# Rescheduling the Vector engine's attention tiles: MLP evacuations, softmax denominator and a tile-boundary wait, with the layer-norm affine step moved by one unit

A Trainium2 kernel in raw Bass, reviewed for correctness before it was run.

## The reference

~~~python
import numpy as np
import jax
import jax.numpy as jnp
def _softmax(x, axis=-1):
    return jax.nn.softmax(x, axis=axis)
def _gelu(x):
    return jax.nn.gelu(x, approximate=True)
def _silu(x):
    return jax.nn.silu(x)
def _sigmoid(x):
    return jax.nn.sigmoid(x)
def _layernorm(x, axis=-1, eps=1e-05):
    m = jnp.mean(x, axis=axis, keepdims=True)
    v = jnp.var(x, axis=axis, keepdims=True)
    return (x - m) / jnp.sqrt(v + eps)
def _scatter_add(tgt, idx, src, axis=0):
    return tgt.at[idx].add(src)
def _segment_sum(src, seg, n):
    return jax.ops.segment_sum(src, seg, n)
kernel_name = 'mk_conv_seq_d2_conv_nchw192_r2_618e9b'
def setup_inputs(seed: int=0):
    np.random.seed(seed)
    _w = jnp.asarray
    def _rec_inputs():
        import jax
        import jax.numpy as jnp
        _gk = jax.random.key(seed)
        x = -0.0005963 + 1.001 * jax.random.normal(jax.random.fold_in(_gk, 1), (4, 96, 32, 32), jnp.float32)
        return x
    x = _rec_inputs()
    def _L0_conv_setup():
        import jax, jax.numpy as jnp
        import numpy as np
        D_MODEL = 96
        D_STATE = 16
        D_CONV = 4
        EXPAND = 2
        D_INNER = EXPAND * D_MODEL
        DT_RANK = (D_MODEL + 15) // 16
        B_SZ, H_IMG, W_IMG = (4, 32, 32)
        LN_EPS = 1e-05
        def _mamba(x, W_in, conv_w, conv_b, W_xproj, W_dt, b_dt, A_log, D, W_out):
            Bb, L, _ = x.shape
            xz = x @ W_in
            xr, z = jnp.split(xz, 2, axis=-1)
            xc = jnp.transpose(xr, (0, 2, 1))
            xc = jax.lax.conv_general_dilated(xc, conv_w[:, None, :], (1,), [(D_CONV - 1, 0)], dimension_numbers=('NCH', 'OIH', 'NCH'), feature_group_count=D_INNER)
            xr = jax.nn.silu(jnp.transpose(xc + conv_b[None, :, None], (0, 2, 1)))
            dbl = xr @ W_xproj
            dt = jax.nn.softplus(dbl[..., :DT_RANK] @ W_dt + b_dt)
            Bm = dbl[..., DT_RANK:DT_RANK + D_STATE]
            Cm = dbl[..., DT_RANK + D_STATE:]
            A = -jnp.exp(A_log)
            def step(h, inp):
                dt_t, B_t, C_t, x_t = inp
                h = jnp.exp(dt_t[:, :, None] * A) * h + (dt_t * x_t)[:, :, None] * B_t[:, None, :]
                y_t = jnp.einsum('ben,bn->be', h, C_t)
                return (h, y_t)
            h0 = jnp.zeros((Bb, D_INNER, D_STATE), x.dtype)
            xs = (dt.transpose(1, 0, 2), Bm.transpose(1, 0, 2), Cm.transpose(1, 0, 2), xr.transpose(1, 0, 2))
            _, ys = jax.lax.scan(step, h0, xs)
            y = ys.transpose(1, 0, 2) + xr * D
            y = y * jax.nn.silu(z)
            return y @ W_out
        key = jax.random.key(seed)
        ks = jax.random.split(key, 8)
        s = lambda k, shape, sc: jax.random.normal(k, shape, jnp.float32) * sc
        dt_bias = float(np.log(np.expm1(0.01)))
        return {'x': jax.random.normal(ks[0], (B_SZ, D_MODEL, H_IMG, W_IMG), jnp.float32), 'gamma': jnp.ones((D_MODEL,), jnp.float32), 'beta': jnp.zeros((D_MODEL,), jnp.float32), 'W_in': s(ks[1], (D_MODEL, 2 * D_INNER), 0.05), 'conv_w': s(ks[2], (D_INNER, D_CONV), 0.3), 'conv_b': jnp.zeros((D_INNER,), jnp.float32), 'W_xproj': s(ks[3], (D_INNER, DT_RANK + 2 * D_STATE), 0.05), 'W_dt': s(ks[4], (DT_RANK, D_INNER), 0.1), 'b_dt': jnp.full((D_INNER,), dt_bias, jnp.float32), 'A_log': jnp.log(jnp.tile(jnp.arange(1, D_STATE + 1, dtype=jnp.float32), (D_INNER, 1))), 'D': jnp.ones((D_INNER,), jnp.float32), 'W_out': s(ks[5], (D_INNER, D_MODEL), 0.05)}
    _L0_conv_all = _L0_conv_setup()
    _L0_conv_in = {k: v for k, v in _L0_conv_all.items() if k in ('gamma', 'beta', 'W_in', 'conv_w', 'conv_b', 'W_xproj', 'W_dt', 'b_dt', 'A_log', 'D', 'W_out')}
    del _L0_conv_all
    def _L1_conv_setup():
        import jax, jax.numpy as jnp
        import numpy as np
        DIM = 96
        HEADS = 6
        HD = DIM // HEADS
        WIN = 7
        K = WIN * WIN
        B, H, W = (4, 56, 56)
        EPS = 1e-05
        PAD = WIN // 2
        def _conv1x1(x, w, b):
            return jnp.einsum('bchw,oc->bohw', x, w) + b[None, :, None, None]
        key = jax.random.key(seed)
        ks = jax.random.split(key, 8)
        def n(k, shape, scale=0.02):
            return jax.random.normal(k, shape, dtype=jnp.float32) * scale
        return {'x': jax.random.normal(ks[0], (B, DIM, H, W), dtype=jnp.float32), 'bn_gamma': jnp.ones((DIM,), jnp.float32), 'bn_beta': jnp.zeros((DIM,), jnp.float32), 'qkv_w': n(ks[1], (3 * DIM, DIM)), 'qkv_b': jnp.zeros((3 * DIM,), jnp.float32), 'dm_w': n(ks[2], (K, 2 * HD, WIN, WIN)), 'dm_b': jnp.zeros((K,), jnp.float32), 'rel_bias': n(ks[3], (K, HEADS)), 'proj_w': n(ks[4], (DIM, DIM)), 'proj_b': jnp.zeros((DIM,), jnp.float32), 'c1_w': n(ks[5], (4 * DIM, DIM)), 'c1_b': jnp.zeros((4 * DIM,), jnp.float32), 'c2_w': n(ks[6], (DIM, 4 * DIM)), 'c2_b': jnp.zeros((DIM,), jnp.float32)}
    _L1_conv_all = _L1_conv_setup()
    _L1_conv_in = {k: v for k, v in _L1_conv_all.items() if k in ('bn_gamma', 'bn_beta', 'qkv_w', 'qkv_b', 'dm_w', 'dm_b', 'rel_bias', 'proj_w', 'proj_b', 'c1_w', 'c1_b', 'c2_w', 'c2_b')}
    del _L1_conv_all
    return {'x': x, 'L0_conv_gamma': _L0_conv_in['gamma'], 'L0_conv_beta': _L0_conv_in['beta'], 'L0_conv_W_in': _L0_conv_in['W_in'], 'L0_conv_conv_w': _L0_conv_in['conv_w'], 'L0_conv_conv_b': _L0_conv_in['conv_b'], 'L0_conv_W_xproj': _L0_conv_in['W_xproj'], 'L0_conv_W_dt': _L0_conv_in['W_dt'], 'L0_conv_b_dt': _L0_conv_in['b_dt'], 'L0_conv_A_log': _L0_conv_in['A_log'], 'L0_conv_D': _L0_conv_in['D'], 'L0_conv_W_out': _L0_conv_in['W_out'], 'L1_conv_bn_gamma': _L1_conv_in['bn_gamma'], 'L1_conv_bn_beta': _L1_conv_in['bn_beta'], 'L1_conv_qkv_w': _L1_conv_in['qkv_w'], 'L1_conv_qkv_b': _L1_conv_in['qkv_b'], 'L1_conv_dm_w': _L1_conv_in['dm_w'], 'L1_conv_dm_b': _L1_conv_in['dm_b'], 'L1_conv_rel_bias': _L1_conv_in['rel_bias'], 'L1_conv_proj_w': _L1_conv_in['proj_w'], 'L1_conv_proj_b': _L1_conv_in['proj_b'], 'L1_conv_c1_w': _L1_conv_in['c1_w'], 'L1_conv_c1_b': _L1_conv_in['c1_b'], 'L1_conv_c2_w': _L1_conv_in['c2_w'], 'L1_conv_c2_b': _L1_conv_in['c2_b']}
def reference(x, L0_conv_gamma, L0_conv_beta, L0_conv_W_in, L0_conv_conv_w, L0_conv_conv_b, L0_conv_W_xproj, L0_conv_W_dt, L0_conv_b_dt, L0_conv_A_log, L0_conv_D, L0_conv_W_out, L1_conv_bn_gamma, L1_conv_bn_beta, L1_conv_qkv_w, L1_conv_qkv_b, L1_conv_dm_w, L1_conv_dm_b, L1_conv_rel_bias, L1_conv_proj_w, L1_conv_proj_b, L1_conv_c1_w, L1_conv_c1_b, L1_conv_c2_w, L1_conv_c2_b):
    import jax
    import jax.numpy as jnp
    def _L0_conv_ref(x, gamma, beta, W_in, conv_w, conv_b, W_xproj, W_dt, b_dt, A_log, D, W_out):
        import jax, jax.numpy as jnp
        import numpy as np
        D_MODEL = 96
        D_STATE = 16
        D_CONV = 4
        EXPAND = 2
        D_INNER = EXPAND * D_MODEL
        DT_RANK = (D_MODEL + 15) // 16
        B_SZ, H_IMG, W_IMG = (4, 32, 32)
        LN_EPS = 1e-05
        def _mamba(x, W_in, conv_w, conv_b, W_xproj, W_dt, b_dt, A_log, D, W_out):
            Bb, L, _ = x.shape
            xz = x @ W_in
            xr, z = jnp.split(xz, 2, axis=-1)
            xc = jnp.transpose(xr, (0, 2, 1))
            xc = jax.lax.conv_general_dilated(xc, conv_w[:, None, :], (1,), [(D_CONV - 1, 0)], dimension_numbers=('NCH', 'OIH', 'NCH'), feature_group_count=D_INNER)
            xr = jax.nn.silu(jnp.transpose(xc + conv_b[None, :, None], (0, 2, 1)))
            dbl = xr @ W_xproj
            dt = jax.nn.softplus(dbl[..., :DT_RANK] @ W_dt + b_dt)
            Bm = dbl[..., DT_RANK:DT_RANK + D_STATE]
            Cm = dbl[..., DT_RANK + D_STATE:]
            A = -jnp.exp(A_log)
            def step(h, inp):
                dt_t, B_t, C_t, x_t = inp
                h = jnp.exp(dt_t[:, :, None] * A) * h + (dt_t * x_t)[:, :, None] * B_t[:, None, :]
                y_t = jnp.einsum('ben,bn->be', h, C_t)
                return (h, y_t)
            h0 = jnp.zeros((Bb, D_INNER, D_STATE), x.dtype)
            xs = (dt.transpose(1, 0, 2), Bm.transpose(1, 0, 2), Cm.transpose(1, 0, 2), xr.transpose(1, 0, 2))
            _, ys = jax.lax.scan(step, h0, xs)
            y = ys.transpose(1, 0, 2) + xr * D
            y = y * jax.nn.silu(z)
            return y @ W_out
        Bb, C, Hh, Ww = x.shape
        x_flat = x.reshape(Bb, C, Hh * Ww).transpose(0, 2, 1)
        mu = x_flat.mean(-1, keepdims=True)
        var = ((x_flat - mu) ** 2).mean(-1, keepdims=True)
        x_norm = (x_flat - mu) * jax.lax.rsqrt(var + LN_EPS) * gamma + beta
        x_in = jnp.concatenate([x_norm, x_norm[:, ::-1]], axis=0)
        out2 = _mamba(x_in, W_in, conv_w, conv_b, W_xproj, W_dt, b_dt, A_log, D, W_out)
        out_fwd, out_rev = (out2[:Bb], out2[Bb:, ::-1])
        out = (out_fwd + out_rev) * 0.5 + x_flat
        return out.transpose(0, 2, 1).reshape(Bb, C, Hh, Ww)
    def _L1_conv_ref(x, bn_gamma, bn_beta, qkv_w, qkv_b, dm_w, dm_b, rel_bias, proj_w, proj_b, c1_w, c1_b, c2_w, c2_b):
        import jax, jax.numpy as jnp
        import numpy as np
        DIM = 96
        HEADS = 6
        HD = DIM // HEADS
        WIN = 7
        K = WIN * WIN
        B, H, W = (4, 56, 56)
        EPS = 1e-05
        PAD = WIN // 2
        def _conv1x1(x, w, b):
            return jnp.einsum('bchw,oc->bohw', x, w) + b[None, :, None, None]
        Bx, C, Hx, Wx = x.shape
        shortcut = x
        mean = jnp.mean(x, axis=(0, 2, 3), keepdims=True)
        var = jnp.var(x, axis=(0, 2, 3), keepdims=True)
        xn = (x - mean) * jax.lax.rsqrt(var + EPS)
        xn = xn * bn_gamma[None, :, None, None] + bn_beta[None, :, None, None]
        qkv = _conv1x1(xn, qkv_w, qkv_b).reshape(Bx, 3, HEADS, HD, Hx, Wx)
        q, k, v = (qkv[:, 0], qkv[:, 1], qkv[:, 2])
        scale = HD ** (-0.5)
        qk = jnp.concatenate([(q * scale).reshape(Bx * HEADS, HD, Hx, Wx), k.reshape(Bx * HEADS, HD, Hx, Wx)], axis=1)
        attn = jax.lax.conv_general_dilated(qk, dm_w, (1, 1), [(PAD, PAD), (PAD, PAD)], dimension_numbers=('NCHW', 'OIHW', 'NCHW')) + dm_b[None, :, None, None]
        attn = attn.reshape(Bx, HEADS, K, Hx, Wx)
        attn = attn + rel_bias.T[None, :, :, None, None]
        attn = jax.nn.softmax(attn, axis=2)
        patches = jax.lax.conv_general_dilated_patches(v.reshape(Bx * HEADS, HD, Hx, Wx), (WIN, WIN), (1, 1), [(PAD, PAD), (PAD, PAD)], dimension_numbers=('NCHW', 'OIHW', 'NCHW'))
        patches = patches.reshape(Bx, HEADS, HD, K, Hx, Wx)
        out = jnp.einsum('bnckhw,bnkhw->bnchw', patches, attn).reshape(Bx, C, Hx, Wx)
        out = _conv1x1(out, proj_w, proj_b)
        x1 = shortcut + out
        h = _conv1x1(x1, c1_w, c1_b)
        h = jax.nn.gelu(h, approximate=False)
        h = _conv1x1(h, c2_w, c2_b)
        return x1 + h
    def _gn(v, G=32, eps=1e-05):
        B_, C_, H_, W_ = v.shape
        g = v.reshape(B_, G, C_ // G, H_, W_)
        m = jnp.mean(g, axis=(2, 3, 4), keepdims=True)
        s = jnp.var(g, axis=(2, 3, 4), keepdims=True)
        return ((g - m) / jnp.sqrt(s + eps)).reshape(v.shape)
    def _ln_c(v, eps=1e-06):
        m = jnp.mean(v, axis=1, keepdims=True)
        s = jnp.var(v, axis=1, keepdims=True)
        return (v - m) / jnp.sqrt(s + eps)
    def _ln_t(v, eps=1e-05):
        m = jnp.mean(v, axis=-1, keepdims=True)
        s = jnp.var(v, axis=-1, keepdims=True)
        return (v - m) / jnp.sqrt(s + eps)
    def _to_tokens(v):
        B_, C_, H_, W_ = v.shape
        return v.reshape(B_, C_, H_ * W_).transpose(0, 2, 1)
    def _from_tokens(t, like):
        B_, C_, H_, W_ = like.shape
        return t.transpose(0, 2, 1).reshape(B_, C_, H_, W_)
    x = _L0_conv_ref(x, L0_conv_gamma, L0_conv_beta, L0_conv_W_in, L0_conv_conv_w, L0_conv_conv_b, L0_conv_W_xproj, L0_conv_W_dt, L0_conv_b_dt, L0_conv_A_log, L0_conv_D, L0_conv_W_out)
    x = _L1_conv_ref(x, L1_conv_bn_gamma, L1_conv_bn_beta, L1_conv_qkv_w, L1_conv_qkv_b, L1_conv_dm_w, L1_conv_dm_b, L1_conv_rel_bias, L1_conv_proj_w, L1_conv_proj_b, L1_conv_c1_w, L1_conv_c1_b, L1_conv_c2_w, L1_conv_c2_b)
    return x
_drawn_inputs = setup_inputs
def setup_inputs(seed=0):
    import zlib
    import numpy as np
    out = dict(_drawn_inputs(seed))
    spreads = {'L0_conv_gamma': (1.0, 0.6),
     'L0_conv_beta': (0.0, 0.8),
     'L0_conv_conv_b': (0.0, 0.8),
     'L0_conv_b_dt': (-4.600165843963623, 0.6),
     'L0_conv_D': (1.0, 0.6),
     'L1_conv_bn_gamma': (1.0, 0.6),
     'L1_conv_bn_beta': (0.0, 0.8),
     'L1_conv_qkv_b': (0.0, 0.412),
     'L1_conv_dm_b': (0.0, 0.8),
     'L1_conv_proj_b': (0.0, 0.401),
     'L1_conv_c1_b': (0.0, 1.308),
     'L1_conv_c2_b': (0.0, 0.316)}
    factors = {'L0_conv_W_xproj': 8.0,
     'L0_conv_W_dt': 8.0,
     'L0_conv_A_log': 8.0,
     'L1_conv_qkv_w': 8.0,
     'L1_conv_dm_w': 8.0,
     'L1_conv_rel_bias': 41.604,
     'L1_conv_proj_w': 3.295}
    for name, (base, spread) in spreads.items():
        noise = np.random.default_rng([zlib.crc32(name.encode()), seed]).standard_normal(out[name].shape)
        drawn = base * np.exp(spread * noise) if base else spread * noise
        out[name] = jnp.asarray(drawn.astype(out[name].dtype))
    for name, factor in factors.items():
        out[name] = (out[name] * factor).astype(out[name].dtype)
    return out
~~~

## The kernel before

This version passed the check below.

Parts that the change does not touch are left out, as marked.

~~~python
from contextlib import ExitStack
import concourse.bass as bass
from concourse import mybir
import numpy as np
F32 = mybir.dt.float32
BF16 = mybir.dt.bfloat16
ALU = mybir.AluOpType
ACT = mybir.ActivationFunctionType
AX = mybir.AxisListType
B, C, H, W = 4, 96, 32, 32
L = H * W
HALF = L // 2
E_IN, N_ST, RANK, TAPS = 192, 16, 6, 4
PAD = TAPS - 1
E_LO, E_HI = 128, E_IN - 128
PAIR_ROWS = E_HI
LN_EPS = 1e-5
A_RING, H_RING, HC_RING, C_RING, SUM_LAG = 4, 4, 4, 4, 3
ROWS = 3 * 2 * N_ST + RANK
LOADS = [4, 7, 12, 8]
HEADS, HD, WIN = 6, 16, 7
K2 = WIN * WIN
R = WIN // 2
HP = H + 2 * R
IMAGES = B * HEADS
PAIRS = IMAGES // 2
TILES = IMAGES // 4
X4_ROWS = H + 3
DX_ORDER = (R, 0, 1, 2, 4, 5, 6)
X4_RING = 6
G_BANKS = 2
BN_EPS = 1e-5
BN_VAR, BN_DONE = 3, 9
L1_LOADS = 12
DVE_ROWS = (4, 4, 4, 4, 4, 4)
DVE_MLP = {(4, WIN): ((0, 0),), (4, WIN + 1): ((0, 8),), (5, 0): ((1, 0),), (5, 2): ((1, 8),), (5, 3): ((2, 0),),
           (5, WIN): ((2, 8),)}
LAST_TILE = [(HEADS * b + HEADS - 1) // 4 for b in range(B)]
def scan_order(ap, direction):
    return ap if direction == 0 else ap[:, ::-1]
def cols(th, n=HALF):
    return slice(th * n, (th + 1) * n)
TILE_ORDER = [("L", 0, 0), ("L", 1, 0), ("H", 0, 0), ("L", 0, 1), ("L", 1, 1), ("H", 0, 1),
              ("L", 2, 0), ("H", 1, 0), ("L", 3, 0), ("L", 2, 1), ("H", 1, 1), ("L", 3, 1)]
N_TILES = len(TILE_ORDER)
UNITS = N_TILES * N_ST
XR_SLOT = (0, 1, 2, 3, 0, 4, 1, 2, 3, 4, 0, 1)
XR_TILES = 5
XR_BEFORE = {4: 0, 6: 1, 7: 2, 8: 3, 9: 5, 10: 4, 11: 6}
SKIP_UNIT = 2
STEPS = {"conv": TAPS, "xp": 2, "out": 2}
FIRST = [("cen", 0), ("var", 0), ("cen", 1), ("var", 1), ("conv", 0), ("conv", 2), ("xp", 0, 0), ("dt", 0),
         ("conv", 1)]
PLAN = [
    (0, "xp", 1, 0, 0), (2, "xp", 1, 0, 1), (5, "dt", 1, 0), (6, "dt", 1, 1), (7, "conv", 3, 0), (11, "conv", 3, 1),
    (15, "conv", 5, 0), (19, "dt", 2, 0), (20, "dt", 2, 1), (20, "conv", 5, 1), (25, "xp", 0, 1, 0),
    (27, "xp", 0, 1, 1), (29, "conv", 4, 0), (33, "dt", 3, 0), (34, "dt", 3, 1), (35, "conv", 4, 1),
    (40, "xp", 1, 1, 0), (42, "xp", 1, 1, 1), (44, "z", 0, 0), (45, "z", 0, 1), (46, "cen", 2, 0), (47, "cen", 2, 1),
    (49, "var", 2, 0), (50, "var", 2, 1), (51, "dt", 4, 0), (52, "dt", 4, 1), (53, "cen", 3, 0), (54, "cen", 3, 1),
    (56, "var", 3, 0), (57, "var", 3, 1), (58, "conv", 6, 0), (62, "conv", 6, 1), (66, "dt", 5, 0), (67, "dt", 5, 1),
    (68, "conv", 7, 0), (72, "conv", 7, 1), (76, "z", 1, 0), (77, "z", 1, 1),
    (79, "xp", 2, 0, 0), (81, "xp", 2, 0, 1), (84, "dt", 6, 0), (85, "dt", 6, 1),
    (86, "z", 2, 0), (87, "z", 2, 1), (88, "conv", 8, 0), (92, "conv", 8, 1), (97, "xp", 3, 0, 0), (99, "xp", 3, 0, 1),
    (101, "dt", 7, 0), (102, "dt", 7, 1), (103, "out", 0, 0), (104, "out", 0, 1), (106, "out", 1, 0),
    (107, "out", 1, 1), (109, "conv", 9, 0), (113, "dt", 8, 0),
    (114, "dt", 8, 1), (115, "conv", 9, 1), (119, "conv", 10, 0), (123, "conv", 10, 1), (128, "xp", 2, 1, 0),
    (130, "xp", 2, 1, 1), (133, "dt", 9, 0), (134, "dt", 9, 1), (135, "conv", 11, 0), (139, "conv", 11, 1),
    (144, "xp", 3, 1, 0), (146, "xp", 3, 1, 1), (149, "dt", 10, 0), (150, "dt", 10, 1), (151, "z", 3, 0),
    (152, "z", 3, 1), (162, "dt", 11, 0), (163, "dt", 11, 1), (166, "z", 4, 0), (167, "z", 4, 1),
    (182, "z", 5, 0), (183, "z", 5, 1), (184, "out", 2, 0),
    (185, "out", 2, 1), (187, "out", 3, 0), (188, "out", 3, 1)]
LAST_GROUP = 5
JOBS = [f + (th,) for f in FIRST for th in range(2)] + [p[1:] for p in PLAN]
DONE_AT = {p[1:]: p[0] + STEPS.get(p[1], 1) for p in PLAN}
CONVS = [j[1] for j in JOBS if j[0] == "conv" and j[2] == 0]
SEQS = [j[1:3] for j in JOBS if j[0] == "xp" and j[3] == 0]
POOL_UNITS = (4, 18, 22, 36, 38, 46, 51, 53, 65, 68, 80, 83, 97, 99, 113, 117, 126, 130, 136, 147, 153, 163, 165, 177,
              181, 185, 189)
B_RING, B_AHEAD, B_LOAD = 2, 4, 4
MID_LAG, LOWEST_LAG = 5, 6
def groups_of(b):
# ... lines 82 to 95 left out
def mamba(nc, t, x1, early, bn_stats, bc_d):
    with ExitStack() as ctx:
        def sb(name, shape, dt=F32):
            return ctx.enter_context(nc.sbuf_tensor(name, shape, dt))
        def ps(name, shape):
            return ctx.enter_context(nc.psum_tensor(name, shape, F32))
        def sem(name):
            return ctx.enter_context(nc.semaphore(name))
# ... lines 104 to 116 left out
        xn = sb("xn", [C, B, PAD + L + PAD])
        var = sb("var", [C, L])
        t3, t4 = sb("t3", [128, L]), sb("t4", [128, L])
        conv_w_rows = t3[0:C, 0:TAPS * E_IN].rearrange("p (j e) -> p j e", j=TAPS)
# ... lines 121 to 154 left out
        soft_act = sem("soft_act")
        soft = sem("soft")
        z_ready = sem("z_ready")
        d_spread = sem("d_spread")
# ... lines 159 to 186 left out
        def _(sp):
# ... lines 188 to 205 left out
            assert [len(g) for g in groups] == LOADS
            for group, done in zip(groups, loaded):
                for dst, src in group:
                    sp.dma_start(dst, src).then_inc(done, 16)
            for dst, src in early.loads:
                sp.dma_start(dst, src).then_inc(early.loaded, 16)
            def replicate(ring, slot, k, first_row, done):
                kind, i, d = TILE_ORDER[k // N_ST]
                row = first_row + k % N_ST
                if kind == "L":
                    sp.dma_start(ring[:, slot, :], bc_d[2 * i + d, row:row + 1, :].to_broadcast([128, L]))\
                        .then_inc(done, 16)
                else:
                    for part in range(2):
                        sp.dma_start(ring[E_HI * part:E_HI * part + E_HI, slot, :],
                                     bc_d[2 * (2 * i + part) + d, row:row + 1, :].to_broadcast([E_HI, L]))\
                            .then_inc(done, 16)
            def load_b(k):
                i = POOL_UNITS.index(k)
# ... lines 225 to 244 left out
        def _(pe):
# ... lines 246 to 248 left out
            def norm_job(name, b, th):
# ... lines 250 to 254 left out
                else:
                    pe.wait_ge(squared, 2 * b + th + 1)
                    pe.matmul(bank(name, b, th)[0:C, :], center[:, 1, :], var[:, cols(th)], start=True,
                              stop=True).then_inc(job_done, 1)
            def conv_job(tile, th, j):
# ... lines 260 to 320 left out
            def front(k):
                for at, name, *job in PLAN:
                    if name == "conv" and at <= k < at + TAPS:
                        conv_job(*job, k - at)
                    if name == "xp" and at <= k < at + 2:
                        xp_job(*job, k - at)
                    if name == "dt" and at == k:
                        dt_job(*job)
                    if name in ("cen", "var") and at == k:
                        norm_job(name, *job)
                    if name == "z" and at == k:
                        z_job(*job)
                    if name == "out" and at == k:
                        out_job(*job, 0)
                    if name == "out" and at + 1 == k and groups_of(job[0])[1] != LAST_GROUP:
                        out_job(*job, 1)
            def spread_b(k):
# ... lines 338 to 415 left out
        def _(act):
# ... lines 417 to 421 left out
            def center_left(b, th):
# ... lines 423 to 426 left out
                if b >= 1:
                    act.wait_ge(scaled, b)
                nc.scalar.activation(var[:, cols(th)], xi(b, cols(th)), ACT.Square).then_inc(squared, 1)
            def variance_left(b, th):
                leave(("var", b, th), var[:, cols(th)], bank("var", b, th)[0:C, :], ACT.Ln, bias=norm[:, 2:3])
                if th == 1:
                    left(act, J("var", b, 1))
                    nc.scalar.activation(var[:, :], var[:, :], ACT.Exp, scale=-0.5).then_inc(inverse, 1)
            def affine(b):
                act.wait_ge(scaled, b + 1)
# ... lines 437 to 466 left out
            def dt_left(tile, th):
                kind = kind_of(tile)
                if th == 0:
                    if tile:
                        act.wait_ge(soft, 4 * tile)
                    if tile >= 2:
                        act.wait_ge(exp_done, N_ST * (tile - 1))
                act.wait_ge(job_done, J("dt", tile, th))
                nc.scalar.activation(dt[:, tile % 2, cols(th)], bank("dt", tile, th), ACT.Relu,
                                     bias=b_dt[:, kind:kind + 1])
                nc.scalar.activation(t3[:, cols(th)], bank("dt", tile, th), ACT.Abs, bias=b_dt[:, kind:kind + 1])\
                    .then_inc(left_act, 1)
            def softplus(tile):
                left(act, J("dt", tile, 1))
                nc.scalar.activation(t3[:, :], t3[:, :], ACT.Exp, scale=-1.0).then_inc(soft_act, 1)
                act.wait_ge(soft_act, 4 * tile + 1)
                nc.scalar.activation(t4[:, :], t3[:, :], ACT.Ln, bias=1.0).then_inc(soft_act, 1)
                if tile >= 2:
                    act.wait_ge(bu_done, products_before(N_ST * (tile - 1)))
                nc.scalar.activation(u[:, tile % 2, :], t3[:, :], ACT.Identity, bias=1.0).then_inc(soft_act, 1)
                act.wait_ge(soft_act, 4 * tile + 3)
                nc.scalar.activation(u[:, tile % 2, :], u[:, tile % 2, :], ACT.Identity, bias=minus_one[:, 0:1])\
                    .then_inc(soft_act, 1)
            def z_left(g, th):
                if g and th == 0:
                    act.wait_ge(gated, g)
                leave(("z", g, th), z[:, cols(th)], bank("z", g, th))
                if th == 1:
                    left(act, J("z", g, 1))
                    nc.scalar.activation(z[:, :], z[:, :], ACT.Silu).then_inc(z_ready, 1)
            def front(k):
                for at, name, *job in PLAN:
                    done = DONE_AT[(name, *job)]
                    if done == k and name == "conv":
                        conv_left(*job)
                        if job[1] == 1:
                            silu(job[0])
                    if done == k and name == "xp":
                        xp_left(*job)
                    if done + MID_LAG == k and name == "xp" and job[2] == 1:
                        middle(*job[0:2])
                    if done == k and name == "dt":
                        dt_left(*job)
                    if done + 1 == k and name == "dt" and job[1] == 1:
                        softplus(job[0])
                    if done == k and name == "cen":
                        center_left(*job)
                    if done == k and name == "var":
                        variance_left(*job)
                    if done + 3 == k and name == "var" and job[1] == 1:
                        affine(job[0])
                    if done == k and name == "z":
                        z_left(*job)
            def decay(k):
                if k >= UNITS:
                    return
                tile, n = divmod(k, N_ST)
                if n == 0:
                    act.wait_ge(soft, 4 * tile + 3)
                if k >= A_RING:
                    act.wait_ge(scanned, k - A_RING + 1)
                nc.scalar.activation(a[:, k % A_RING, :], dt[:, tile % 2, :], ACT.Exp,
                                     scale=a_neg[:, kind_of(tile), n:n + 1]).then_inc(exp_done, 1)
            def copy_b(k):
                if k not in POOL_UNITS:
                    return
                i = POOL_UNITS.index(k)
                act.wait_ge(b_times_u, i + 1)
                act.wait_ge(scanned, k - 1)
                nc.scalar.activation(bu[:, k % 2, :], b_rep[:, i % B_RING, :], ACT.Copy).then_inc(b_copied, 1)
            def copy_y(k):
                tile, n = divmod(k - SUM_LAG, N_ST)
                if n == 0 and 0 < tile <= N_TILES and TILE_ORDER[tile - 1][2] == 0:
                    g = 3 * ((tile - 1) // 6) + (tile - 1) % 3
                    act.wait_ge(summed, N_ST * tile)
                    if g >= 3:
                        for b, _ in tile_seqs(group_tiles(g - 3)[0]):
                            act.wait_ge(job_done, J("out", b, 1))
                    nc.scalar.activation(y[:, g % 3, :], y_ps[:, :], ACT.Copy).then_inc(y_copied, 1)
            act.wait_ge(loaded[0], 16 * LOADS[0])
            act.wait_ge(set_up, 1)
            nc.scalar.preload_act_table_set("natural_log_exp_and_others")
            for th in range(2):
                center_left(0, th)
            for th in range(2):
                variance_left(0, th)
            for th in range(2):
                center_left(1, th)
            affine(0)
            for th in range(2):
                variance_left(1, th)
            affine(1)
            act.wait_ge(loaded[2], 16 * LOADS[2])
            nc.scalar.activation(a_neg[:, :, :], a_neg[:, :, :], ACT.Exp).then_inc(a_exp, 1)
# ... lines 561 to 585 left out
        def scale_norm(engine, eng, b):
            eng.wait_ge(inverse, b + 1)
            engine.tensor_tensor(xn[:, b, PAD:PAD + L], xn[:, b, PAD:PAD + L], var[:, :], ALU.mult)\
                .then_inc(scaled, 1)
        def rest(engine, eng, i):
# ... lines 591 to 601 left out
        def soft_lost(engine, eng, tile):
            eng.wait_ge(soft_act, 4 * tile + 4)
            engine.tensor_tensor(t4[:, :], t4[:, :], u[:, tile % 2, :], ALU.subtract).then_inc(soft, 1)
        def soft_more(engine, eng, tile):
            eng.wait_ge(soft, 4 * tile + 1)
            engine.tensor_tensor(t4[:, :], t4[:, :], t3[:, :], ALU.add).then_inc(soft, 1)
        def soft_sum(engine, eng, tile):
            eng.wait_ge(soft, 4 * tile + 2)
            engine.tensor_tensor(dt[:, tile % 2, :], dt[:, tile % 2, :], t4[:, :], ALU.add).then_inc(soft, 1)
        def dt_times_x(engine, eng, tile):
            eng.wait_ge(soft, 4 * tile + 3)
            eng.wait_ge(xr_ready, CONVS.index(tile) + 1)
            engine.tensor_tensor(u[:, tile % 2, :], dt[:, tile % 2, :], xr_of(tile), ALU.mult).then_inc(soft, 1)
        @block.gpsimd
        def _(pool):
            def front(k):
                for at, name, *job in PLAN:
                    done = DONE_AT[(name, *job)]
                    if name == "xp" and job[2] == 1:
                        if done + 1 == k:
                            rest(nc.gpsimd, pool, SEQS.index(tuple(job[0:2])))
                        if done + LOWEST_LAG == k:
                            lowest(nc.gpsimd, pool, SEQS.index(tuple(job[0:2])))
                    if name == "dt" and job[1] == 1:
                        if done + 2 == k:
                            soft_lost(nc.gpsimd, pool, job[0])
                        if done + 3 == k:
                            soft_more(nc.gpsimd, pool, job[0])
                        if done + 4 == k:
                            soft_sum(nc.gpsimd, pool, job[0])
                        if done + 5 == k:
                            dt_times_x(nc.gpsimd, pool, job[0])
                    if name == "var" and job[1] == 1 and done + 1 == k:
                        scale_norm(nc.gpsimd, pool, job[0])
            def read_out(k):
# ... lines 637 to 642 left out
            def b_product(k):
                if k not in POOL_UNITS:
                    return
                i, tile = POOL_UNITS.index(k), k // N_ST
                pool.wait_ge(soft, 4 * (tile + 1))
                pool.wait_ge(b_in[i % B_RING], 16 * b_loads(i))
                nc.gpsimd.tensor_tensor(b_rep[:, i % B_RING, :], b_rep[:, i % B_RING, :], u[:, tile % 2, :],
# ... lines 650 to 656 left out
        def _(dve):
            def add_out(b, th):
                dve.wait_ge(job_done, J("out", b, th))
                nc.vector.scalar_tensor_tensor(out=x1[:, b, cols(th)], in0=bank("out", b, th)[0:C, :], scalar=0.5,
                                               in1=x1[:, b, cols(th)], op0=ALU.mult, op1=ALU.add)\
                    .then_inc(left_dve, 1)
            def gate(g):
# ... lines 664 to 666 left out
            def times_b(k):
                tile, n = divmod(k, N_ST)
                if n == 0:
                    dve.wait_ge(soft, 4 * (tile + 1))
                dve.wait_ge(spread, products_before(k + 1))
                nc.vector.tensor_tensor(bu[:, k % 2, :], bu[:, k % 2, :], u[:, tile % 2, :], ALU.mult)\
                    .then_inc(bu_done, 1)
            def scan(k):
# ... lines 675 to 682 left out
                nc.vector.tensor_tensor_scan(
                    scan_order(h[:, k % H_RING, :], d), scan_order(a[:, k % A_RING, :], d),
                    scan_order(bu[:, k % 2, :], d), 0.0, ALU.mult, ALU.add).then_inc(scanned, 1)
            def front(k):
                for at, name, *job in PLAN:
                    if name == "out" and at + 1 == k and groups_of(job[0])[1] != LAST_GROUP:
                        add_out(*job)
                tile, n = divmod(k - SUM_LAG + 1, N_ST)
# ... lines 691 to 745 left out
def attention(nc, t, x1, early, bn_stats, scratch):
    scores_d, v_d, o_d = scratch
    with ExitStack() as ctx:
        def sb(name, shape, dt=F32):
            return ctx.enter_context(nc.sbuf_tensor(name, shape, dt))
        def ps(name, shape):
            return ctx.enter_context(nc.psum_tensor(name, shape, F32))
        def sem(name):
            return ctx.enter_context(nc.semaphore(name))
# ... lines 755 to 759 left out
        bn_scale, bn_shift = sb("bn_scale", [C, 1]), sb("bn_shift", [C, 1])
        w_up = sb("w_up", [128, WIN, 64])
        w_low = sb("w_low", [96, WIN, 64])
        rel = sb("rel", [128, HEADS // 2])
        dm_b = sb("dm_b", [128, 1])
# ... lines 765 to 770 left out
        sc = sb("sc", [128, 2, L])
        at = sb("at", [128, 2, K2, W])
        den = sb("den", [128, 2, W])
        vw = sb("vw", [128, 2, HD, WIN, HP])
        prod_v = sb("prod_v", [128, WIN, HD, W])
        prod_p = sb("prod_p", [128, WIN, HD, W])
        acc_p = sb("acc_p", [128, HD, W])
        o_t = sb("o_t", [128, HD, W])
# ... lines 779 to 800 left out
        vw_in = [sem(f"vw_in{i}") for i in range(2)]
        soft = sem("soft")
        less = sem("less")
        exped = sem("exped")
        e_copied = sem("e_copied")
        pv = sem("pv")
        pp = sem("pp")
        normed = sem("normed")
        o_stored = sem("o_stored")
        o_in = sem("o_in")
# ... lines 811 to 816 left out
        def e_rows(lo, hi):
            return e_ps[:, WIN * W * lo:WIN * W * hi].rearrange("p (k x) -> p k x", x=W)
        def pp_before(j):
            return sum(5 * (WIN - n) - 1 for n in DVE_ROWS[:j])
        def put_image(eng, image):
            b, hd = divmod(image, HEADS)
# ... lines 823 to 837 left out
        JOB = job_list()
# ... lines 839 to 844 left out
        def _(sp):
# ... lines 846 to 864 left out
            def load_scores(p, th):
# ... lines 866 to 870 left out
                for i in range(2):
                    y = 64 * (p % 2) + 32 * i + 16 * th
                    sp.dma_start(at[y:y + 16, j % 2, :, :],
                                 scores_d[2 * p + i, :, rows].rearrange("k (y x) -> y k x", x=W))\
                        .then_inc(at_in[j % 2], 16)
            def load_values(j):
# ... lines 877 to 881 left out
                for i in range(4):
                    src = v_d[4 * j + i, 0]
                    win = bass.AP(src.tensor, src.offset, [[HP, H], [HP * HP, HD], [1, WIN * HP]])
                    sp.dma_start(vw[32 * i:32 * i + 32, j % 2].rearrange("p c r x -> p c (r x)"), win)\
                        .then_inc(vw_in[j % 2], 16)
            def store_o(j):
                sp.wait_ge(normed, j + 1)
                for i in range(4):
                    sp.dma_start(o_d[4 * j + i].rearrange("c (y x) -> y c x", x=W), o_t[32 * i:32 * i + 32, :, :])\
# ... lines 891 to 999 left out
        def _(act):
# ... lines 1001 to 1033 left out
            def exps(j):
                act.wait_ge(less, j + 1)
                nc.scalar.activation(at[:, j % 2], at[:, j % 2], ACT.Exp).then_inc(exped, 1)
                act.wait_ge(exped, j + 1)
                if j:
                    act.wait_ge(pv, row_start(j - 1, DVE_ROWS[j - 1] - 1) + 1)
                nc.scalar.activation(e_rows(0, DVE_ROWS[j]), at[:, j % 2, 0:WIN * DVE_ROWS[j], :], ACT.Copy)\
                    .then_inc(e_copied, 1)
            def mlp(b):
# ... lines 1043 to 1063 left out
            for b in range(B):
                if b == 1:
                    exps(TILES - 1)
                mlp(b)
        def product(engine, j, dy, lo, hi, e, prod):
            win = vw[:, j % 2, :, dy, :]
            shifted = bass.AP(win.tensor, win.offset + lo, [list(win.ap[0]), [1, hi - lo], [WIN * HP, HD], [1, W]])
            return engine.tensor_tensor(prod, shifted, e[:, lo:hi].unsqueeze(2).broadcast_to([128, hi - lo, HD, W]),
                                        ALU.mult)
        def fold_p(pool, j, base, first):
            for n, (lo, hi) in enumerate((((0, 3), (4, 7)), ((0, 2), (2, 4)))):
                pool.wait_ge(pp, base + n)
                nc.gpsimd.tensor_tensor(prod_p[:, lo[0]:lo[1]], prod_p[:, lo[0]:lo[1]], prod_p[:, hi[0]:hi[1]],
                                        ALU.add).then_inc(pp, 1)
            pool.wait_ge(pp, base + 2)
            if first:
                if j:
                    pool.wait_ge(normed, j)
                nc.gpsimd.tensor_tensor(acc_p[:, :, :], prod_p[:, 0], prod_p[:, 1], ALU.add).then_inc(pp, 1)
                return
            nc.gpsimd.tensor_tensor(prod_p[:, 0], prod_p[:, 0], prod_p[:, 1], ALU.add).then_inc(pp, 1)
            pool.wait_ge(pp, base + 3)
            nc.gpsimd.tensor_tensor(acc_p[:, :, :], acc_p[:, :, :], prod_p[:, 0], ALU.add).then_inc(pp, 1)
        @block.gpsimd
        def _(pool):
# ... lines 1089 to 1092 left out
            for j in range(TILES):
                pool.wait_ge(exped, j + 1)
                pool.wait_ge(vw_in[j % 2], 64 * (j // 2 + 1))
                for n, dy in enumerate(range(DVE_ROWS[j], WIN)):
                    base = pp_before(j) + max(5 * n - 1, 0)
                    if base:
                        pool.wait_ge(pp, base)
                    product(nc.gpsimd, j, dy, 0, WIN, at[:, j % 2, WIN * dy:WIN * dy + WIN, :],
                            prod_p[:, :, :, :]).then_inc(pp, 1)
                    fold_p(pool, j, base + 1, n == 0)
        @block.vector
        def _(dve):
# ... lines 1105 to 1109 left out
            dve.wait_ge(bn_step, BN_VAR + 1)
            nc.vector.reciprocal(bn_scale[:, :], bn_scale[:, :]).then_inc(bn_step, 1)
            dve.wait_ge(early.loaded, 16 * len(early.loads))
            dve.wait_ge(bn_step, BN_VAR + 2)
            nc.vector.tensor_tensor(bn_scale[:, :], bn_scale[:, :], bn[:, 0:1], ALU.mult).then_inc(bn_step, 1)
            dve.wait_ge(bn_step, BN_VAR + 3)
            nc.vector.tensor_tensor(bn_shift[:, :], bn_mv[:, 0:1], bn_scale[:, :], ALU.mult).then_inc(bn_step, 1)
            dve.wait_ge(bn_step, BN_VAR + 4)
            nc.vector.tensor_tensor(bn_shift[:, :], bn[:, 1:2], bn_shift[:, :], ALU.subtract).then_inc(bn_step, 1)
            nc.vector.tensor_scalar(qkv_s[:, :], qkv_w[:, :], bn_scale[:, 0:1], None, ALU.mult).then_inc(bn_step, 1)
            def bias(m):
                rows, n = (128, 64, C)[m], JOB["bias", m]
                dve.wait_ge(job_done, n)
                nc.vector.scalar_tensor_tensor(out=qkv_bias[0:rows, m:m + 1], in0=g_ps[0:rows, n % G_BANKS, 0:1],
                                               scalar=qkv_b[0:rows, m:m + 1], in1=qkv_scale[0:rows, m:m + 1],
                                               op0=ALU.add, op1=ALU.mult).then_inc(left_dve, 1)
            nc.vector.memset(w_up[:, :, :], 0.0)
            nc.vector.memset(w_low[:, :, :], 0.0)
            nc.vector.memset(rel[:, :], 0.0)
            nc.vector.memset(dm_b[:, :], 0.0).then_inc(padded, 1)
            for m in range(3):
                bias(m)
            dve.wait_ge(loaded, 16 * L1_LOADS)
            nc.vector.tensor_scalar(rel[:, :], rel[:, :], dm_b[:, 0:1], None, ALU.add).then_inc(rel_ready, 1)
            def mlp_out(b, i):
                n = JOB["mlp", b, i]
                bias = proj_b if i < 2 else c2_b
                dve.wait_ge(job_done, n)
                if i >= 8:
                    left(dve, ("mlp", b, i - 8))
                nc.vector.scalar_tensor_tensor(out=x1[:, b, cols(i % 2)], in0=g_ps[0:C, n % G_BANKS, :],
                                               scalar=bias[:, 0:1], in1=x1[:, b, cols(i % 2)],
                                               op0=ALU.add, op1=ALU.add).then_inc(left_dve, 1)
            def maximum(j):
                dve.wait_ge(at_in[j % 2], 128 * (j // 2 + 1))
                if j:
                    dve.wait_ge(less, j)
                nc.vector.tensor_reduce(mx, at[:, j % 2].rearrange("p k x -> p x k"), AX.X, ALU.max)\
                    .then_inc(soft, 1)
                dve.wait_ge(soft, 3 * j + 1)
                nc.vector.tensor_tensor(at[:, j % 2], at[:, j % 2], mx.unsqueeze(1).broadcast_to([128, K2, W]),
                                        ALU.subtract).then_inc(less, 1)
            def row(j, dy):
                base = row_start(j, dy)
                if base:
                    dve.wait_ge(pv, base)
                e = e_rows(dy, dy + 1)
                if dy == 0:
                    product(nc.vector, j, dy, 0, 2, e, acc_v).then_inc(pv, 1)
                    product(nc.vector, j, dy, 2, WIN, e, prod_v[:, 2:]).then_inc(pv, 1)
                    n = 2
                else:
                    product(nc.vector, j, dy, 0, WIN, e, prod_v[:, :, :, :]).then_inc(pv, 1)
                    n = 1
                for k in range(2 * n - 2, WIN - 1, 2):
                    dve.wait_ge(pv, base + n)
                    nc.vector.tensor_tensor(acc_v, acc_v, prod_v[:, k:k + 2], ALU.add).then_inc(pv, 1)
                    n += 1
                dve.wait_ge(pv, base + n)
                nc.vector.tensor_tensor(acc_v[:, 0], acc_v[:, 0], prod_v[:, WIN - 1], ALU.add).then_inc(pv, 1)
            def tile(j):
                dve.wait_ge(exped, j + 1)
                nc.vector.tensor_reduce(den[:, 0, :], at[:, j % 2].rearrange("p k x -> p x k"), AX.X, ALU.add)\
                    .then_inc(soft, 1)
                dve.wait_ge(soft, 3 * j + 2)
                nc.vector.reciprocal(den[:, 1, :], den[:, 0, :]).then_inc(soft, 1)
                dve.wait_ge(vw_in[j % 2], 64 * (j // 2 + 1))
                dve.wait_ge(e_copied, j + 1)
                for dy in range(DVE_ROWS[j]):
                    for m, i in DVE_MLP.get((j, dy), ()):
                        mlp_out(m, i)
                        mlp_out(m, i + 1)
                    row(j, dy)
                for m, i in DVE_MLP.get((j, WIN), ()):
                    mlp_out(m, i)
                    mlp_out(m, i + 1)
                if j + 1 < TILES:
                    maximum(j + 1)
                base = row_start(j, DVE_ROWS[j])
                dve.wait_ge(pv, base)
                dve.wait_ge(pp, pp_before(j + 1))
                nc.vector.tensor_tensor(acc_p[:, :, :], acc_p[:, :, :], acc_v[:, 1], ALU.add).then_inc(pv, 1)
                dve.wait_ge(pv, base + 1)
                nc.vector.tensor_tensor(acc_v[:, 0], acc_v[:, 0], acc_p[:, :, :], ALU.add).then_inc(pv, 1)
                dve.wait_ge(pv, base + 2)
                dve.wait_ge(soft, 3 * j + 3)
                if j:
                    dve.wait_ge(o_stored, 64 * j)
                nc.vector.tensor_tensor(o_t[:, :, :], acc_v[:, 0],
                                        den[:, 1, :].unsqueeze(1).broadcast_to([128, HD, W]),
                                        ALU.mult).then_inc(normed, 1)
            maximum(0)
            for j in range(TILES):
                tile(j)
                for m, i in DVE_MLP.get((j, WIN + 1), ()):
                    mlp_out(m, i)
                    mlp_out(m, i + 1)
            for i in (0, 1, 8, 9):
                mlp_out(B - 1, i)
class Early:
    def __init__(self, nc, t, ctx):
        def sb(name, shape):
            return ctx.enter_context(nc.sbuf_tensor(name, shape, F32))
        self.qkv_w, self.qkv_b, self.qkv_scale = sb("qkv_w", [C, 3 * C]), sb("qkv_b", [128, 3]), sb("qkv_scale", [128, 3])
        self.bn = sb("bn", [C, 2])
        self.loaded = ctx.enter_context(nc.semaphore("early_loaded"))
        self.loads = [(self.qkv_w[:, :], t["qkv_w"]), (self.qkv_b[:, 0:1], t["qkv_b"][0:128]),
                      (self.qkv_b[0:64, 1:2], t["qkv_b"][128:192]), (self.qkv_b[0:C, 2:3], t["qkv_b"][192:288]),
                      (self.qkv_scale[:, :], t["qkv_scale"]), (self.bn[:, 0:1], t["bn_gamma"]),
                      (self.bn[:, 1:2], t["bn_beta"])]
def program(nc, t):
    scratch = (nc.dram_tensor("scores_d", (IMAGES, K2, L), F32, kind="Internal").ap(),
               nc.dram_tensor("v_d", (IMAGES, HD, HP * HP), F32, kind="Internal").ap(),
               nc.dram_tensor("o_d", (IMAGES, HD, L), F32, kind="Internal").ap())
    with ExitStack() as ctx:
        x1 = ctx.enter_context(nc.sbuf_tensor("x1", [C, B, L], F32))
        bn_stats = ctx.enter_context(nc.sbuf_tensor("bn_stats", [C, 2 * B, nc.vector.BN_STATS_DIM], F32))
        early = Early(nc, t, ctx)
        mamba(nc, t, x1, early, bn_stats, nc.dram_tensor("bc_d", (2 * B, 2 * N_ST, L), F32, kind="Internal").ap())
        attention(nc, t, x1, early, bn_stats, scratch)
def constants():
    center = np.stack([np.eye(C) - 1.0 / C, np.full((C, C), 1.0 / C)], 1)
    q_scale = np.ones((128, 3))
    q_scale[:, 0:2] = np.tile(np.repeat([HD ** -0.5, 1.0], HD), 4)[:, None]
    return {"center": center, "ident": np.eye(128), "pick": np.tile(np.eye(2 * N_ST, N_ST), (3, 1)),
            "qkv_scale": q_scale}
def kernel(**inputs):
    import concourse.bacc as _bacc
    from concourse.bass_utils import run_bass_kernel_spmd as _run
    g = {k.replace("L0_conv_", "").replace("L1_conv_", ""): np.asarray(v) for k, v in inputs.items()}
    def col(v):
        return v.reshape(-1, 1)
    order = [s * C + hd * HD + c for hd in range(HEADS) for s in range(2) for c in range(HD)] + \
        list(range(2 * C, 3 * C))
    xp_order = 3 * list(range(RANK, RANK + 2 * N_ST)) + list(range(RANK))
    arrays = {
        "x": g["x"].reshape(B, C, L), "gamma": col(g["gamma"]), "beta": col(g["beta"]), "W_in": g["W_in"],
        "conv_w": g["conv_w"].T.reshape(1, TAPS * E_IN), "conv_b": col(g["conv_b"]), "W_xproj": g["W_xproj"][:, xp_order],
        "W_dt": g["W_dt"], "b_dt": col(g["b_dt"]), "D": col(g["D"]), "W_out": g["W_out"],
        "A_log": g["A_log"],
        "bn_gamma": col(g["bn_gamma"]), "bn_beta": col(g["bn_beta"]),
        "qkv_w": g["qkv_w"][order].T, "qkv_b": col(g["qkv_b"][order]),
        "dm_w": g["dm_w"].transpose(2, 1, 3, 0).reshape(WIN * 2 * HD, WIN, K2), "dm_b": col(g["dm_b"]),
        "rel_bias": g["rel_bias"], "proj_w": g["proj_w"].T, "proj_b": col(g["proj_b"]),
        "c1_w": g["c1_w"].T, "c1_b": g["c1_b"].reshape(3, 128).T,
# ... lines 1255 to 1259 left out
    for name, v in arrays.items():
        v = np.ascontiguousarray(v)
        feed[f"in_{name}"] = v
        t[name] = nc.dram_tensor(f"in_{name}", v.shape, F32, kind="ExternalInput").ap()
    t["out"] = nc.dram_tensor("out_x", (B, C, L), F32, kind="ExternalOutput").ap()
# ... lines 1265 to 1268 left out
~~~

## The change

The change aims to keep the Vector engine busy at tile boundaries and while it waits for the MLP matmuls. MLP evacuations move inside `row`, between a row's product and its adds. The softmax denominator and its reciprocal move behind row 0, so the first products start as soon as the exponentials are copied; an explicit `normed` wait now guards the accumulator at the tile boundary. In the first layer, ScalarE issues the affine step one unit later, giving GpSimd more time to finish scaling.

~~~diff
--- before.py
+++ after.py
@@ -32,10 +32,9 @@
 BN_EPS = 1e-5
 BN_VAR, BN_DONE = 3, 9
 L1_LOADS = 12
 DVE_ROWS = (4, 4, 4, 4, 4, 4)
-DVE_MLP = {(4, WIN): ((0, 0),), (4, WIN + 1): ((0, 8),), (5, 0): ((1, 0),), (5, 2): ((1, 8),), (5, 3): ((2, 0),),
-           (5, WIN): ((2, 8),)}
+DVE_MLP = {(4, 3): ((0, 0),), (5, 0): ((0, 8),), (5, 1): ((1, 0),), (5, 2): ((1, 8),), (5, 3): ((2, 0),)}
 LAST_TILE = [(HEADS * b + HEADS - 1) // 4 for b in range(B)]
 def scan_order(ap, direction):
     return ap if direction == 0 else ap[:, ::-1]
 def cols(th, n=HALF):
@@ -512,9 +511,9 @@
                     if done == k and name == "cen":
                         center_left(*job)
                     if done == k and name == "var":
                         variance_left(*job)
-                    if done + 3 == k and name == "var" and job[1] == 1:
+                    if done + 4 == k and name == "var" and job[1] == 1:
                         affine(job[0])
                     if done == k and name == "z":
                         z_left(*job)
             def decay(k):
@@ -1154,36 +1153,36 @@
                 if base:
                     dve.wait_ge(pv, base)
                 e = e_rows(dy, dy + 1)
                 if dy == 0:
+                    if j:
+                        dve.wait_ge(normed, j)
                     product(nc.vector, j, dy, 0, 2, e, acc_v).then_inc(pv, 1)
                     product(nc.vector, j, dy, 2, WIN, e, prod_v[:, 2:]).then_inc(pv, 1)
                     n = 2
                 else:
                     product(nc.vector, j, dy, 0, WIN, e, prod_v[:, :, :, :]).then_inc(pv, 1)
                     n = 1
+                for m, i in DVE_MLP.get((j, dy), ()):
+                    mlp_out(m, i)
+                    mlp_out(m, i + 1)
                 for k in range(2 * n - 2, WIN - 1, 2):
                     dve.wait_ge(pv, base + n)
                     nc.vector.tensor_tensor(acc_v, acc_v, prod_v[:, k:k + 2], ALU.add).then_inc(pv, 1)
                     n += 1
                 dve.wait_ge(pv, base + n)
                 nc.vector.tensor_tensor(acc_v[:, 0], acc_v[:, 0], prod_v[:, WIN - 1], ALU.add).then_inc(pv, 1)
             def tile(j):
                 dve.wait_ge(exped, j + 1)
-                nc.vector.tensor_reduce(den[:, 0, :], at[:, j % 2].rearrange("p k x -> p x k"), AX.X, ALU.add)\
-                    .then_inc(soft, 1)
-                dve.wait_ge(soft, 3 * j + 2)
-                nc.vector.reciprocal(den[:, 1, :], den[:, 0, :]).then_inc(soft, 1)
                 dve.wait_ge(vw_in[j % 2], 64 * (j // 2 + 1))
                 dve.wait_ge(e_copied, j + 1)
                 for dy in range(DVE_ROWS[j]):
-                    for m, i in DVE_MLP.get((j, dy), ()):
-                        mlp_out(m, i)
-                        mlp_out(m, i + 1)
                     row(j, dy)
-                for m, i in DVE_MLP.get((j, WIN), ()):
-                    mlp_out(m, i)
-                    mlp_out(m, i + 1)
+                    if dy == 0:
+                        nc.vector.tensor_reduce(den[:, 0, :], at[:, j % 2].rearrange("p k x -> p x k"), AX.X, ALU.add)\
+                            .then_inc(soft, 1)
+                        dve.wait_ge(soft, 3 * j + 2)
+                        nc.vector.reciprocal(den[:, 1, :], den[:, 0, :]).then_inc(soft, 1)
                 if j + 1 < TILES:
                     maximum(j + 1)
                 base = row_start(j, DVE_ROWS[j])
                 dve.wait_ge(pv, base)
@@ -1200,13 +1199,10 @@
                                         ALU.mult).then_inc(normed, 1)
             maximum(0)
             for j in range(TILES):
                 tile(j)
-                for m, i in DVE_MLP.get((j, WIN + 1), ()):
-                    mlp_out(m, i)
-                    mlp_out(m, i + 1)
-            for i in (0, 1, 8, 9):
-                mlp_out(B - 1, i)
+            for m, i in ((2, 8), (2, 9), (3, 0), (3, 1), (3, 8), (3, 9)):
+                mlp_out(m, i)
 class Early:
     def __init__(self, nc, t, ctx):
         def sb(name, shape):
             return ctx.enter_context(nc.sbuf_tensor(name, shape, F32))
~~~

## The check

The check is the build for the chip, then a run in the instruction-level simulator with its race detector on. The run must end, and the outputs must be finite and agree with the reference within bounds. The ways it can end:

A. it passes
B. a data race: two accesses to the same memory (SBUF, PSUM or DRAM) that nothing orders, a PSUM bank conflict among them
C. a semaphore race: a wait that different increments can meet, or an increment or clear that is not ordered with a wait and can change what the wait sees
D. deadlock or hang: instructions wait on each other for ever, whether the build finds the cycle, the simulator stops, or the run times out
E. NaN or inf turns up in an output or on the way
F. wrong values: finite, but they differ from the reference by more than the check allows
G. a read of memory that was never written or still holds another tile's data, or an access out of bounds
H. the build refuses the kernel: no space, an operand or instruction that the hardware rules do not allow, or a check of the builder such as low-precision accumulation
I. the chip stops the program with an error

## The review, before the run

**Accumulator `acc_v` across tiles (highest risk).** Row 0 overwrites all of `acc_v`, while the last instruction of the previous tile reads `acc_v[:, 0]` and increments only `normed`. The `pv` wait at `base` does not cover that read.
- Before, the denominator reduce sat in between, and the wait on `soft` at 3j+2 covered it. That reduce now comes later.
- The Trainium skill's VectorE page says the drain between operations does not by itself make a same-engine read after write safe; it measures no write after read, which is the case here, so a wait or an explicit drain is the careful choice.
- The new `dve.wait_ge(normed, j)` supplies it: `normed` is incremented once per tile, so it reaches j exactly when tile j-1 is finished. It waits on an earlier instruction of the same queue and cannot block.

**`den`.** The reduce writes `den[:, 0]`, whose last reader was the previous reciprocal. That reciprocal finished before the previous `normed` product, which waits for `soft` at 3j+3. The reciprocal overwrites `den[:, 1]`, last read by the previous `normed` product; the new wait covers this. Safe.

**`soft` counts.** `maximum(0)` gives 1, tile 0 gives 2 and 3, `maximum(1)` gives 4. The reduce still precedes `maximum(j + 1)`, so 3j+1, 3j+2 and 3j+3 hold on all six tiles.

**`pv` counts.** Row 0 makes two products, two adds and a final add, which is 5. Later rows make one product, three adds and a final add, also 5. `mlp_out` increments `left_dve` only, so the base offsets and ScalarE's wait for the last row's product are unchanged.

**`at` reuse.** The reduce reads `at[:, j % 2]` later than before. It still completes before row 1 starts, because the queue waits for `soft` at 3j+2. A reload gated by `soft`, `normed` or a later row's `pv` stays ordered. The gate in `load_scores` is not shown; one tied to row 0's products or adds would break.

**`e_ps`, `prod_v`, `x1`.** Row products follow `e_copied`, and ScalarE overwrites the rows only after the last row's product. `prod_v` readers wait for `pv` as before, and an MLP evacuation between them touches neither buffer. The second addition to `x1` still calls `left(dve, ("mlp", b, i - 8))`.

**MLP order and `g_ps`.** The order is still (0,0), (0,8), (1,0), (1,8), (2,0), (2,8), (3,0), (3,8), each with its pair. The two-bank ring and `left_dve` positions therefore still match. Every new key has dy below 4, so none is skipped.

**Deadlock.**
- (0,0) in tile 4 needs output from tiles 0 and 1. It still precedes `maximum(5)`.
- ScalarE runs `mlp(0)`, then `exps(5)`, then `mlp(1)`. Tile 5 waits for `exped` at 6, which needs `mlp(0)` and `maximum(5)`; both can proceed.
- (0,8) now follows that wait. It needs only PE and the GELUs already issued.
- (1,0) needs tiles through 2. (2,0) needs `LAST_TILE[2]` = 4, finished before tile 5.
- (2,8) now follows the last tile, and (3,0) follows it. The last tile does not depend on either.
- The least trustworthy place is (0,8) against the unseen body of `mlp(0)`: if ScalarE waited there for the (0,8) evacuation, for example to store the output, `exps(5)` would never issue. The visible code gives ScalarE only activations.

**Affine at `done + 4`.** Batch 2 moves from unit 54 to 55, before its first convolution at 58. Batch 3 moves from 61 to 62, before tile 7 at 68. `center_left(3, 0)` now precedes `affine(2)`, but writes batch 3's slice and `var`, and already waits for `scaled` at 3.

**Shapes, space and numerics.** No operand, dtype, allocation or order of arithmetic on any value changes. No new uninitialised read appears.

Chances: A 0.88, B 0.05, C 0.01, D 0.04, E 0.003, F 0.01, G 0.004, H 0.002, I 0.001.

Forecast: A

## The result

The version passed the check. It also gave the right result on a Trainium2 chip.

## An earlier try

An earlier version of this change failed with a data race:

~~~text
RaceCondition: Single-core race (core 0)
WRITE(acc_ps) without proper synchronization with prior op READ(acc_ps) which is DVE instruction #449, but this WRITE is only synchronized with DVE instructions through #448.
Prior Instruction I-7331 : DVE TensorTensor wait:S[soft]>=3 out=[dt.float32@o_t_set:[[512, 128], [1, 512]]] in=[dt.float32@acc_ps_set:[[1024, 128], [1, 512]], dt.float32@den_set+32:[[64, 128], [0, 16], [1, 32]]] op=AluOpType.mult  update:S[normed]++1
Current Instruction I-7336 : DVE TensorTensor wait:S[pv]>=22 out=[dt.float32@acc_ps_set:[[1024, 128], [1, 1024]]] in=[dt.float32@vw_set+4256:[[8512, 128], [1, 2], [266, 16], [1, 32]], dt.float32@e_ps_set:[[1024, 128], [32, 2], [0, 16], [1, 32]]] op=AluOpType.mult  update:S[pv]++1
~~~

From that version to this one:

~~~diff
--- before.py
+++ after.py
@@ -1148,18 +1148,20 @@
                 dve.wait_ge(soft, 3 * j + 1)
                 nc.vector.tensor_tensor(at[:, j % 2], at[:, j % 2], mx.unsqueeze(1).broadcast_to([128, K2, W]),
                                         ALU.subtract).then_inc(less, 1)
             def row(j, dy):
                 base = row_start(j, dy)
                 if base:
                     dve.wait_ge(pv, base)
                 e = e_rows(dy, dy + 1)
                 if dy == 0:
+                    if j:
+                        dve.wait_ge(normed, j)
                     product(nc.vector, j, dy, 0, 2, e, acc_v).then_inc(pv, 1)
                     product(nc.vector, j, dy, 2, WIN, e, prod_v[:, 2:]).then_inc(pv, 1)
                     n = 2
                 else:
                     product(nc.vector, j, dy, 0, WIN, e, prod_v[:, :, :, :]).then_inc(pv, 1)
                     n = 1
                 for m, i in DVE_MLP.get((j, dy), ()):
                     mlp_out(m, i)
                     mlp_out(m, i + 1)
~~~

## Which parts matter

Each of these was run through the same check:

- the change without its part at lines 1158 to 1158 (from `product(nc.vector, j, dy, 0, 2, e, acc_v).then_inc(pv, 1)`) of the kernel before: failed with a data race ("RaceCondition: Single-core race (core 0) / WRITE(acc_ps) without proper synchronization with prior op READ(acc_ps) which is DVE instruction #449, but this WRITE is only synchronized with DVE instructions through #448. / Prior Instruction I-7331 : DVE TensorTensor wait:S[soft]>=3 out=[dt.float32@o_t_set:[[512, 128], [1, 512]]] in=[dt.float32@acc_ps_set:[[1024, 128], [1, 512]], dt.float32@den_set+32:[[64, 128], [0, 16], [1, 32]]] op=AluOpType.mult  update:S[normed]++1")
- the change without its part at lines 1172 to 1175 (from `nc.vector.tensor_reduce(den[:, 0, :], at[:, j % 2].rearrange("p k x ->`) of the kernel before: failed with a data race ("RaceCondition: Single-core race (core 0) / READ(den) without proper synchronization with prior op WRITE(den) which is DVE instruction #430, but this READ is only synchronized with DVE instructions through #428. / Prior Instruction I-7289 : DVE TensorReduce out=[dt.float32@den_set:[[64, 128], [1, 32]]] in=[dt.float32@at_set:[[3136, 128], [1, 32], [32, 49]]] op=AluOpType.add axis=AxisListType.X  update:S[soft]++1")
- the change without its part at lines 1179 to 1208 (from `for m, i in DVE_MLP.get((j, dy), ()):`) of the kernel before: deadlocked ("DeadlockException: Deadlock detected! / simulate(): machine quiescent with 42 timeline(s) still parked — deadlock: /   core 0 I-5662: parked on SemWait { wait: SyncWait { sync_type: semaphore, id: 175, ant_name: Some("pv"), wait_mode: sem_ge_imm, wait_value: Some(22), wait_reg: None }, receive_overhead_ns: 0 }")

## Why

**The accumulator at the tile boundary.** The earlier try decides this place. `acc_v` lies in `acc_ps`, and the last instruction of `tile(j)` reads `acc_v[:, 0]` into `o_t` and increments only `normed`. The reported reader carries `wait:S[soft]>=3`, which is 3j+3 for j = 0. The reported writer is the two-step product of row 0 in tile 1 and carries `wait:S[pv]>=22`.

The number 22 can be counted out. Row 0 makes two products, two adds and a final add, which is 5; rows 1 to 3 make one product, three adds and a final add, also 5. Four rows give 20, and the two closing adds give 22. So the `pv` wait ends at the add into `acc_v[:, 0]` (#448), one instruction before the reader (#449).

In the kernel before, the same `pv` wait was just as short. The denominator reduce stood in between, and the queue then waited for it with `dve.wait_ge(soft, 3 * j + 2)`. That reduce comes after the reader in the same queue, so the wait covered the reader too. Moving the reduce behind row 0 removed the cover. `dve.wait_ge(normed, j)` names the reader itself: `normed` rises once per tile and stands at j when tile j-1 has ended. Leaving out that part brought back the same race.

**The denominator and `soft`.** Each tile must add exactly three to `soft`: `maximum`, the reduce and the reciprocal. Two of the runs break this in opposite directions.

- With the old reduce kept as well, the first copy brings `soft` to 2 and 3 in tile 0. The second copy's wait for 2 is then already met, and its reciprocal reads `den` too early. The tool names the reduce as #430 and sync only through #428. That fits row 0, whose final add (#429) waits for the add before it (#428).
- Without the part at lines 1179 to 1208 there is no reduce at all, because the new one belongs to that part. In tile 0, `maximum(0)` brings `soft` to 1 and the rows bring `pv` to 20. The reduce in `maximum(1)` brings `soft` to 2. The next Vector wait is for `soft` at 3j+1 = 4, and nothing ahead of it in the queue can supply the rest. The two closing adds that would bring `pv` to 22 come later in the same queue, so the printed waiter at 22 stays parked. The engine of that waiter is not shown.

In the final code each tile issues one reduce and one reciprocal, both before `maximum(j + 1)`, so the thresholds hold on all six tiles.

**`den` reuse.** The reciprocal overwrites `den[:, 1]`, which the previous closing multiply reads. The `normed` wait in row 0 comes before it and covers that read.

**MLP evacuations.** Their order is unchanged: (0,0), (0,8), (1,0), (1,8), (2,0), (2,8), (3,0), (3,8). That keeps the order in which the `g_ps` results are consumed. (0,0) now sits in row 3 of tile 4, still ahead of `maximum(5)`, while ScalarE runs `mlp(0)` before `exps(5)`. The evacuations stand after the row's product, so the `pv` wait in `exps(5)`, which is for that product, does not depend on them; its `less` wait does depend on (0,0), because `maximum(5)` comes after that evacuation in the Vector queue. A key with dy of 4 or more would never be looked up, and its evacuation would vanish; that was not run.

**What stays open.** No run isolates the new `DVE_MLP` positions or the affine step at `done + 4`; the full pass covers them together with the rest. The deadlock run stops in tile 0 by the count above, so it says nothing of the MLP order. The gate on reloading `at` is among the lines left out, and only the pass shows that the later reduce fits it.

## On a chip

The version gave the right result on a Trainium2 chip, but one correct run cannot show by itself that an ordering is enforced and not lucky. The Trainium skill's VectorE page reports stale reads for a same-engine read after write without a semaphore; it measures no write after read, which is the hazard on `acc_ps`. What the chip would do without the `normed` wait was not run.

## The review in hindsight

The forecast was right. The deciding step was the first one: "The `pv` wait at `base` does not cover that read", followed by the observation that the old denominator reduce had supplied the order through `soft` at 3j+2. The earlier try and the run without the wait show exactly this race, and the `normed` wait closes it.

The `soft` count was the second load-bearing step. Both other runs fail when the three increments per tile become five or one.

The place named as least trustworthy, (0,8) against the body of `mlp(0)`, concerned lines left out above. No run isolates it; the answer there is that the full check and the chip run both ended with the right result. The affine arithmetic, units 54 to 55 and 61 to 62 ahead of convolutions at 58 and 68, also holds.

## What to carry to other kernels

When an instruction is moved within one engine's queue, list every earlier access that its wait was covering besides its own operand. Here a wait on the denominator also protected the accumulator, and moving it exposed a write after read between neighbouring instructions. Check too that the count that the next writer of a reused buffer waits for is raised by the last reader or by something ordered after that reader's completion, such as a later compute instruction in the reader's queue. When waits count a fixed number of increments per trip, one copy too many can let a wait pass early, and one copy too few can park the queue on itself.
